# A change to a kernel

A Trainium2 kernel in raw Bass. Each change is traced through the code before it is run; then its result is given, and at the end why.

## The inputs

From the reference program:

~~~python
kernel_name = 'mk_prb_d2_jaxref_r4_91a37f'
~~~

The reference program's inputs, by name, type and shape:

~~~text
L0_attn_x: float32 [1, 4096, 256]
L0_attn_Wq: float32 [1024, 256]
L0_attn_Wk: float32 [1024, 256]
L0_attn_Wv: float32 [1024, 256]
L0_attn_Wo: float32 [256, 1024]
L0_attn_Wg: float32 [16, 256]
L0_attn_Wb: float32 [16, 256]
L0_attn_cq_w: float32 [1024, 1, 4]
L0_attn_cq_b: float32 [1024]
L0_attn_ck_w: float32 [1024, 1, 4]
L0_attn_ck_b: float32 [1024]
L0_attn_cv_w: float32 [1024, 1, 4]
L0_attn_cv_b: float32 [1024]
L0_ffn_router_w: float32 [16, 256]
L0_ffn_router_bias: float32 [16]
L0_ffn_up_proj: float32 [16, 256, 128]
L0_ffn_gate_proj: float32 [16, 256, 128]
L0_ffn_down_proj: float32 [16, 128, 256]
L0_ffn_sh_gate: float32 [256, 256]
L0_ffn_sh_up: float32 [256, 256]
L0_ffn_sh_down: float32 [256, 256]
L1_attn_Wq: float32 [256, 256]
L1_attn_bq: float32 [256]
L1_attn_Wk: float32 [256, 256]
L1_attn_bk: float32 [256]
L1_attn_Wv: float32 [256, 256]
L1_attn_bv: float32 [256]
L1_attn_Wo: float32 [256, 256]
L1_attn_bo: float32 [256]
L1_ffn_router_prob: float32 [4, 512, 4]
L1_ffn_norm_w: float32 [256]
L1_ffn_norm_b: float32 [256]
L1_ffn_q_w: float32 [256, 256]
L1_ffn_q_b: float32 [256]
L1_ffn_k_w: float32 [256, 256]
L1_ffn_k_b: float32 [256]
L1_ffn_v_w: float32 [256, 256]
L1_ffn_v_b: float32 [256]
L1_ffn_o_w: float32 [256, 256]
L1_ffn_o_b: float32 [256]
~~~

## The kernel

This version passes the check below. Parts that the changes do not touch are left out, as marked.

~~~python
from contextlib import ExitStack
import numpy as np
import concourse.bass as bass
from concourse import mybir
F32 = mybir.dt.float32
F16 = mybir.dt.float16
U32 = mybir.dt.uint32
ALU = mybir.AluOpType
ACT = mybir.ActivationFunctionType
AX = mybir.AxisListType
P = 128
T = 4096
D = 256
KC = D // P
NT = T // P
BLK = 512
NB = T // BLK
H0, KD = 16, 64
NPAIR = H0 * KD // P
C = 64
NCH = T // C
CPB = BLK // C
LEVELS = 6
TAPS = 4
NE, HID = 16, 128
# ... lines 26 to 30 left out
HF = 8
# ... lines 32 to 37 left out
def shape_constants():
    p = np.arange(P)
    half, s = p // C, p % C
# ... lines 41 to 50 left out
    couples = (s[:, None] // 2 == t[None, :] // 2) * (s[:, None] % 2 < 1) * (t[None, :] % 2 >= 1) * 1.0
    eye_c = (s[:, None] == t[None, :]).astype(float)
# ... lines 53 to 81 left out
def spread(ap, shape):
    return ap.to_broadcast(shape)
# ... lines 84 to 93 left out
def phase_norm_router(nc, g, ctx):
    def sb(name, shape, dt=F32):
        return ctx.enter_context(nc.sbuf_tensor(name, shape, dt))
    def ps(name, shape):
        return ctx.enter_context(nc.psum_tensor(name, shape, F32))
# ... lines 99 to 123 left out
    both = sb("both", [P, NT, NE])
# ... lines 125 to 162 left out
    cum_d, rows_d, sums_out = sem("cum_d"), sem("rows_d"), sem("sums_out")
# ... lines 164 to 304 left out
        po = nc.gpsimd
# ... lines 306 to 351 left out
    def _(pe):
        te = nc.tensor
        pe.wait_ge(w_in, 48)
        pe.wait_ge(g.const_in, 16)
        def products(i, odd):
# ... lines 357 to 401 left out
def phase_projections(nc, g, ctx):
    def sb(name, shape, dt=F32):
        return ctx.enter_context(nc.sbuf_tensor(name, shape, dt))
# ... lines 405 to 430 left out
    conv_in, scaled, cleared, zero_d, tiny_d, slots_out = sem("conv_in"), sem("scaled"), sem("cleared"), sem("zero"), sem("tiny"), sem("slots_out")
# ... lines 432 to 466 left out
        te = nc.tensor
# ... lines 468 to 529 left out
    def _(dve):
        v = nc.vector
        dve.wait_ge(conv_in, 32)
        v.tensor_scalar(conv_w[:, QUERIES], conv_w[:, QUERIES], KD ** -0.5, None, ALU.mult).then_inc(scaled, 1)
        v.tensor_scalar(conv_b[:, QUERIES], conv_b[:, QUERIES], KD ** -0.5, None, ALU.mult).then_inc(scaled, 1)
        dve.wait_ge(scaled, 2)
        dve.wait_ge(cleared, 1)
        def taps(j, n, p, h):
            dve.wait_ge(raw_d, j * NB + (h + 1) * (NB // HALVES))
            rows = conv_of(n, p)[:, h * HB:(h + 1) * HB]
            for tap in range(HALO):
                if tap:
                    dve.wait_ge(tap_d, (j * HALVES + h) * (HALO - 1) + tap)
                v.scalar_tensor_tensor(rows, raw[:, j % 2, tap + h * HB:tap + (h + 1) * HB], conv_w[:, n, p, tap:tap + 1], rows,
                                       ALU.mult, ALU.add).then_inc(tap_d if tap < HALO - 1 else done_d, 1)
        def scale_keys(p, q):
            piece = conv_k[:, p % 2, q * QB:(q + 1) * QB]
            dve.wait_ge(rec_d, p * QUARTERS + q + 1)
            v.scalar_tensor_tensor(piece, norm[:, q * QB:(q + 1) * QB], 1e12, piece, ALU.min, ALU.mult).then_inc(key_d, 1)
# ... lines 549 to 557 left out
    def _(pool):
        po = nc.gpsimd
        po.memset(zero[:], 0.0).then_inc(zero_d, 1)
        po.memset(tiny[:], 1e-30).then_inc(tiny_d, 1)
        po.memset(raw[:, :, 0:HALO], 0.0).then_inc(cleared, 1)
def phase_delta(nc, g, ctx):
    def sb(name, shape, dt=F32):
        return ctx.enter_context(nc.sbuf_tensor(name, shape, dt))
    def ps(name, banks=1):
        return ctx.enter_context(nc.psum_tensor(name, [P, NPAIR, banks * C], F32))
# ... lines 568 to 571 left out
    def sem2(name):
        return [sem(f"{name}{x}") for x in range(2)]
    W = [P, NPAIR, C]
    NL = LEVELS - 1
# ... lines 576 to 578 left out
    k_t, q_t = kq_t[:, 0], kq_t[:, 1]
    v_t = sb("v_t", [P, 2, NPAIR, 2, C])
    sums = sb("sums", [P, 2, NPAIR, C])
    sums_k = sb("sums_k", [P, 2, NPAIR, C])
# ... lines 583 to 597 stand in the diff
    u = sb("u", W)
    state = sb("state", W)
    state_dec = sb("state_dec", W)
# ... lines 601 to 608 stand in the diff
    rows_in = [sem(f"rows_in{r}") for r in range(2)]
    scattered = [sem(f"scattered{r}") for r in range(2)]
    place_d = sem("place")
    wo_in, cleared = sem("wo_in"), sem("cleared")
    old_d, res_d, ress_d, w_d, u_d, o_d, ocp_d = (sem(s) for s in ("old", "res", "ress", "w", "u", "o", "ocp"))
    new_d, sdec_d, state_d = (sem(s) for s in ("new", "sdec", "state"))
    proj_d, tok_d = sem("proj"), sem("tok")
# ... lines 616 to 622 stand in the diff
    def over_pairs(ap):
        return spread(ap.unsqueeze(1), W)
    B32 = C // 2
    SAME, OTHER = range(2)
    def blocks_of(h):
        to = (1 - h) * C
        for a in range(2):
            for b in range(2):
                yield (slice(h * C + b * B32, h * C + (b + 1) * B32), slice(a * B32, (a + 1) * B32),
                       slice(to + a * B32, to + (a + 1) * B32), slice(b * B32, (b + 1) * B32))
    def half_of(h):
        return slice(h * C, (h + 1) * C)
    class Couple:
        def __init__(self, c):
# ... lines 637 to 642 stand in the diff
            self.previous = [c * 2 + x - 1 for x in range(2)]
            self.older = [c * 2 + x - 3 for x in range(2)]
            self.filled = (c // 2 + 1) * 16
            self.emptied = c // 2 * 32
            self.ring = [self.odd * 2 + x for x in range(2)]
    def couple(c):
        return Couple(c) if 0 <= c <= LAST else None
    def couples(one):
# ... lines 651 to 654 left out
    def _(sp):
        def load_sums(dst, n, swapped, done):
            for x in range(2):
                for h in range(2):
                    half = 1 - h if swapped else h
                    sp.dma_start(dst[half * C:(half + 1) * C, x].rearrange("p n t -> p (n t)"),
                                 spread(g.sums_d[bass.ds(n.chunk[x], 1), h, :], [C, NPAIR * C])).then_inc(done[n.odd], 16)
# ... lines 662 to 664 left out
        def one(post, pre, ahead):
# ... lines 666 to 671 left out
            if ahead.c > 1:
                for x in range(2):
                    sp.wait_ge(kr_d[x], ahead.before)
                    sp.wait_ge(kg_d[x], ahead.before)
            load("k", k_t, ahead).then_inc(k_in[ahead.odd], 16)
            if ahead.c > 1:
                for x in range(2):
                    sp.wait_ge(kq_d[x], ahead.before)
# ... lines 680 to 694 left out
        couples(one)
# ... lines 696 to 698 left out
    def _(pe):
        te = nc.tensor
        def product(p, h, out, to, lhs, rhs, start=True, stop=True, shared=False):
            return te.matmul(out[half_of(h if to == SAME else 1 - h), p, :], lhs(p, half_of(h)), rhs(p, half_of(h)), start=start, stop=stop,
                             skip_group_check=shared)
        def of(buffer, r=None):
            if r is None:
                return lambda p, hs: buffer[hs, p, :]
            return lambda p, hs: buffer[hs, r, p, :]
        def of_couple(buffer, r):
            return lambda p, hs: buffer[hs, r // 2, p, r % 2, :]
        def of_const(name):
            return lambda p, hs: g.c(name)[hs, :]
        def wait_keys(n, x):
            pe.wait_ge(k_in[n.odd], n.filled)
            pe.wait_ge(q_in[n.odd], n.filled)
            if x == 0:
                if n.c > 1:
                    pe.wait_ge(ress_d, n.ended[1] - 4)
                    pe.wait_ge(state_d, n.ended[1] - 3)
                if n.c > 0:
                    pe.wait_ge(upper_d[1], n.last)
                    pe.wait_ge(att_d[1], n.last)
            else:
                pe.wait_ge(upper_d[0], n.now)
                pe.wait_ge(att_d[0], n.now)
        def keys(n, x):
            key = of_couple(k_t, n.ring[x])
# ... lines 727 to 752 stand in the diff
            if x == 1:
                pe.wait_ge(ress_d, n.ended[0])
            elif pre is not None:
                pe.wait_ge(upper_d[1], pre.now)
# ... lines 757 to 778 stand in the diff
            pe.wait_ge(old_d, n.ended[x])
            pe.wait_ge(att_d[x], n.now)
            pe.wait_ge(u_d, n.ended[x])
        def new_outputs(n, x):
            return lambda p, h: product(p, h, p_o, OTHER, of(u), of(qk, n.ring[x]), start=False, stop=p == NPAIR - 1, shared=True)
        def wait_new(n, x, pre):
            pe.wait_ge(rows_d[x], n.now)
            pe.wait_ge(u_d, n.ended[x])
            if x == 1:
                pe.wait_ge(state_d, n.ended[1])
            elif pre is not None:
                pe.wait_ge(upper_d[1], pre.now)
                pe.wait_ge(att_d[1], pre.now)
        def new_state(n, x):
            return lambda p, h: product(p, h, p_n, OTHER, of(k_row, x), of(u))
        def project(n, pairs):
            out = p_u[:].rearrange("p n t -> p (n t)")
            if pairs[0] == 0:
                pe.wait_ge(wo_in, 16)
                pe.wait_ge(ocp_d, n.ended[1])
            for p in pairs:
# ... lines 800 to 929 stand in the diff
                act.wait_ge(kg_d[x], n.last)
                act.wait_ge(qg_d[x], n.last)
            act.wait_ge(sums_k_in[n.odd], n.filled * SUM_LOADS)
            a.activation(grow[:, x, :, 1:], sums_k[:, x], ACT.Exp).then_inc(grow_d[x], 1)
        def related(n, x):
            act.wait_ge(min_d[x], n.now)
            gaps = rel[:, n.ring[x], :, 1:]
            a.activation(gaps, gaps, ACT.Exp).then_inc(rel_d[x], 1)
        def keep_values(n, x, h):
            if h == 0:
                if n.c > 0:
                    act.wait_ge(ress_d, n.previous[x])
                act.wait_ge(vt_d[x], n.now)
            for from_p, from_t, to_p, to_t in blocks_of(h):
# ... lines 944 to 998 stand in the diff
        v = nc.vector
        v.memset(state[:], 0.0).then_inc(state_d, 1)
        masks = g.c("doublings").rearrange("p (n t) -> p n t", n=NL)
# ... lines 1002 to 1015 stand in the diff
                dve.wait_ge(val_d[0], n.now)
            elif n.c > 0:
                dve.wait_ge(val_d[1], n.last)
            v.transpose(v_turned[:], v_t[:, n.odd, :, x, :]).then_inc(vt_d[x], 1)
        def residual(n, x):
            dve.wait_ge(w_d, n.begun[x])
            dve.wait_ge(val_d[x], n.now)
            dve.wait_ge(res_d, n.ended[x])
            v.tensor_tensor(resid[:], v_row[:, x], p_r, ALU.subtract).then_inc(ress_d, 1)
        def attention(n, x):
            r = n.ring[x]
            if n.c > 1:
                dve.wait_ge(o_d, n.older[x])
            dve.wait_ge(rel_d[x], n.now)
            dve.wait_ge(kq_d[x], n.now)
            v.tensor_tensor(qk[:, r], p_kq[:, :, C:2 * C], rel[:, r, :, 1:], ALU.mult).then_inc(att_d[x], 1)
        def take_updates(n, x):
            dve.wait_ge(new_d, n.begun[x])
            dve.wait_ge(o_d, n.begun[x])
            dve.wait_ge(w_d, n.ended[x])
            v.tensor_tensor(u[:], p_u[:], per_pair(g.beta, n.chunk[x]), ALU.mult).then_inc(u_d, 1)
        def take_state(n, x):
# ... lines 1038 to 1118 stand in the diff
                pool.wait_ge(att_d[x], n.before)
                pool.wait_ge(relb_d[x], n.before)
                pool.wait_ge(rows_d[x], n.before)
            pool.wait_ge(sums_in[n.odd], n.filled * SUM_LOADS)
            po.tensor_tensor(gaps, sums[:, x], per_pair(g.cum, n.chunk[x]), ALU.subtract).then_inc(diff_d[x], 1)
            pool.wait_ge(diff_d[x], n.now)
            po.tensor_tensor(gaps, gaps, over_pairs(g.c("future")), ALU.add).then_inc(min_d[x], 1)
        def grow_keys(n, x):
            if n.c > 0:
                pool.wait_ge(res_d, n.previous[x])
            pool.wait_ge(grow_d[x], n.now)
            pool.wait_ge(k_in[n.odd], n.filled)
            po.tensor_tensor(k_g[:, x], k_t[:, n.odd, :, x, :], grow[:, x, :, 0:C], ALU.mult).then_inc(kg_d[x], 1)
        def grow_queries(n, x):
            if n.c > 0:
                pool.wait_ge(o_d, n.previous[x])
            pool.wait_ge(grow_d[x], n.now)
            pool.wait_ge(q_in[n.odd], n.filled)
            po.tensor_tensor(q_g[:, x], q_t[:, n.odd, :, x, :], grow[:, x, :, 1:], ALU.mult).then_inc(qg_d[x], 1)
        def decay_state(n, x):
            pool.wait_ge(grow_d[x], n.now)
# ... lines 1140 to 1158 stand in the diff
            po.tensor_copy(place[:, n.odd, :], g.slot[:, bass.ds(n.c, 1), :].rearrange("p a k -> p (a k)")).then_inc(place_d, 1)
            wait_each(pool, (place_d, n.now), (rows_in[n.odd], n.filled))
            for k in range(TOPK):
                po.indirect_dma_start(g.slots_d[:, :], bass.IndirectOffsetOnAxis(ap=place[:, n.odd, k:k + 1], axis=0),
                                      rows[:, n.odd, :], None).then_inc(scattered[n.odd], 16)
        def one(post, pre, ahead):
# ... lines 1165 to 1184 stand in the diff
                minus_eye(ahead, 0)
                first_inverse(ahead, 0)
                minus_eye(ahead, 1)
                first_inverse(ahead, 1)
        couples(one)
def phase_experts(nc, g, ctx):
    def sb(name, shape, dt=F32):
        return ctx.enter_context(nc.sbuf_tensor(name, shape, dt))
# ... lines 1193 to 1209 left out
    banks = [ctx.enter_context(nc.psum_tensor(f"e_bank{n}", [P, BLK], F32)) for n in range(8)]
# ... lines 1211 to 1224 left out
    def _(sp):
# ... lines 1226 to 1232 left out
        for c in range(KC):
            for half, w in ((slice(0, HID), "gate_p"), (slice(HID, 2 * HID), "up_w")):
# ... lines 1235 to 1248 left out
        te = nc.tensor
# ... lines 1250 to 1375 left out
def phase_second_norm(nc, g, ctx):
    def sb(name, shape, dt=F32):
        return ctx.enter_context(nc.sbuf_tensor(name, shape, dt))
    def ps(name):
        return ctx.enter_context(nc.psum_tensor(name, [P, 512], F32))
# ... lines 1381 to 1419 left out
        ps(n) for n in ("ps_xn", "ps_z", "ps_kv", "ps_q", "ps_qk", "ps_v", "ps_sum"))
    w_in, ready, pad_out = sem("w_in"), sem("ready"), sem("pad_out")
    cleared = sem("cleared")
    x_d = [sem(f"x_in{r}") for r in range(2)]
    routed_in = [sem(f"routed_in{r}") for r in range(2)]
    half_d, routed_d, x1_d, st1_d, mv1_d, ve1_d, rs1_d, xn1_d, st2_d, mv2_d, ve2_d, rs2_d, z_d = (
        sem(n) for n in ("half", "routed", "x1", "st1", "mv1", "ve1", "rs1", "xn1", "st2", "mv2", "ve2", "rs2", "z"))
# ... lines 1427 to 1488 left out
        po = nc.gpsimd
# ... lines 1490 to 1533 left out
    def _(pe):
        te = nc.tensor
        pe.wait_ge(w_in, 16 * LOADS)
        def turn(b):
# ... lines 1538 to 1582 left out
        def one(ahead, a, b, c, d):
            if d is not None:
                sums(d)
            if c is not None:
                linear(c)
                nested_values(c)
            if b is not None:
                turn(b)
            if c is not None:
                nested_queries_keys(c)
# ... lines 1593 to 1626 left out
        def one(ahead, a, b, c, d):
            if c is not None:
                key_exp(c)
            if d is not None:
                low(d)
            if c is not None:
                query_exp(c)
            if b is not None:
                keep_turned(b)
            if c is not None:
                high(c)
        steps(act, one)
    @block.vector
    def _(dve):
# ... lines 1641 to 1651 left out
        def residual(a):
# ... lines 1653 to 1725 left out
def phase_attention(nc, g, ctx):
    def sb(name, shape, dt=F32):
        return ctx.enter_context(nc.sbuf_tensor(name, shape, dt))
# ... lines 1729 to 1738 left out
    VW = 2 * DF
# ... lines 1740 to 1742 left out
    NMAX = 2 * SUB * KB
# ... lines 1744 to 1752 left out
    keys = sb("keys", [P, HF, T], F16)
# ... lines 1754 to 1778 left out
    p_o = ctx.enter_context(nc.psum_tensor("p_o", [P, BLK], F32))
    p_f = ctx.enter_context(nc.psum_tensor("p_f", [P, BLK], F32))
    w_in, cleared, ready = sem("w_in"), sem("cleared"), sem("ready")
# ... lines 1782 to 1785 left out
    o_d, num_d, inv_d, attn_d = sem("o"), sem("num"), sem("inv"), sem("attn")
# ... lines 1787 to 1800 left out
    def max_step(k):
        hh, rest = divmod(k, NMAX // 2)
# ... lines 1803 to 1826 left out
        def one(b, before):
            sp.wait_ge(nums_d, b * KC)
            sp.dma_start(lin_q[:], g.lin_q_d[:, :, bass.ds(b * BLK, BLK)].rearrange("c p t -> p c t")).then_inc(lq_in, 16)
            for p in range(HP):
                sp.wait_ge(s_d, (b * HP + p + 1) * NKT)
                load_queries(b + 1, p)
                if p == 0:
                    if before is not None:
                        store(before)
                    sp.wait_ge(out_d, b * SUB)
                    sp.dma_start(base[:], g.base_d[bass.ds(b * BLK, BLK), :].rearrange("(s p) d -> p s d", p=P)).then_inc(base_in, 16)
# ... lines 1838 to 1842 left out
        po = nc.gpsimd
# ... lines 1844 to 1884 left out
    def _(pe):
        te = nc.tensor
        def max_product(n, p, k):
            hh, sub, kb = max_step(k)
# ... lines 1889 to 1902 left out
        def values(n, p, j, hh):
# ... lines 1904 to 1907 left out
            product = te.matmul(p_o[64 * hh:64 * hh + VW, :], g.v_one[:, j, p, hh:hh + 2, :].rearrange("p a d -> p (a d)"), prob[:, j % 2, hh, :],
# ... lines 1909 to 1983 left out
        for hh in range(2):
# ... lines 1985 to 2016 left out
    def _(dve):
        v = nc.vector
        def max_reduce(n, k):
            hh, sub, kb = max_step(k)
# ... lines 2021 to 2085 left out
        last = NB * HP - 1
# ... lines 2087 to 2100 left out
def build(nc, shapes):
# ... lines 2102 to 2113 left out
    with ExitStack() as whole:
        def sb(name, shape, dt=F32):
            return whole.enter_context(nc.sbuf_tensor(name, shape, dt))
# ... lines 2117 to 2121 left out
        g.beta = sb("beta", [P, NCH, NPAIR])
# ... lines 2123 to 2130 left out
        with ExitStack() as until_sum:
            def sb3(name, shape):
                return until_sum.enter_context(nc.sbuf_tensor(name, shape, F32))
# ... lines 2134 to 2198 left out
~~~

## The check

Each version is built for the chip and then run in the instruction-level simulator with its race detector on. The run must end, and the outputs must be finite and agree with the reference within bounds. A version can fail by a data race, a semaphore race, a deadlock, NaN or inf, wrong values, a read of memory that it has not written, or a refusal by the build. The simulator fills memory that was never written with NaN and refuses most reads of bytes that still belong to an earlier tile.

## Change 1, to the kernel above

~~~diff
--- before.py
+++ after.py
@@ -583,15 +583,17 @@
     wo = sb("wo", [P, NPAIR, D])
     grow = sb("grow", [P, 2, NPAIR, C + 1])
     rel = sb("rel", [P, 4, NPAIR, C + 1])
-    upper = sb("upper", [P, 4, NPAIR, C])
+    upper = [sb(f"upper{x}", W) for x in range(2)]
     k_g, q_g = (sb(n, [P, 2, NPAIR, C]) for n in ("k_g", "q_g"))
     v_turned = sb("v_turned", W)
     v_row = sb("v_row", [P, 2, NPAIR, C])
     qk = sb("qk", [P, 4, NPAIR, C])
-    inv = [sb(f"inv{x}", W) for x in range(2)]
+    both = [sb(f"both{x}", [P, NPAIR, 2 * C]) for x in range(2)]
     inv_half = [sb(f"inv_half{x}", W) for x in range(2)]
     inv_low = [sb(f"inv_low{x}", W) for x in range(2)]
+    turned = [sb(f"turned{x}", W) for x in range(2)]
     step = [sb(f"step{x}", W) for x in range(2)]
+    step_last = [sb(f"step_last{x}", W) for x in range(2)]
     inv_fin = [sb(f"inv_fin{x}", W) for x in range(2)]
     k_row = sb("k_row", [P, 2, NPAIR, C])
     resid = sb("resid", W)
@@ -601,8 +603,7 @@
     o_t = sb("o_t", [P, NPAIR, 2, C])
     rows = sb("rows", [P, 2, D])
     place = sb("place", [P, 2, TOPK], U32)
-    p_pre = [ps(f"pd_pre{x}") for x in range(2)]
-    p_low = [ps(f"pd_low{x}") for x in range(2)]
+    p_both = [ps(f"pd_both{x}", 2) for x in range(2)]
     p_o, p_u, p_kq = ps("pd_o"), ps("pd_u"), ps("pd_kq", 2)
     p_r, p_n = (p_kq[:, b * NPAIR // 2:(b + 1) * NPAIR // 2, :].rearrange("p n (a t) -> p (n a) t", t=C) for b in range(2))
     sums_in, sums_k_in, k_in, q_in, v_in = ([sem(f"{n}_in{r}") for r in range(2)] for n in ("sums", "sums_k", "k", "q", "v"))
@@ -616,7 +617,7 @@
     diff_d, min_d, grow_d, rel_d, relb_d, qg_d, kg_d = (sem2(s) for s in ("diff", "min", "grow", "rel", "relb", "qg", "kg"))
     kq_d, kr_d, rows_d, upper_d, minus_d, att_d, inv1_d, vt_d, val_d = (
         sem2(s) for s in ("kq", "kr", "rows", "upper", "minus", "att", "inv1", "vt", "val"))
-    half_d, step_d, lowc_d, upmm_d, up_d = (sem2(s) for s in ("half", "step", "lowc", "upmm", "up"))
+    first_d, turn_d, step_d, last_d, upmm_d, up_d = (sem2(s) for s in ("first", "turn", "step", "last", "upmm", "up"))
     g.used_sems = sems
     def per_pair(t, c):
         return spread(t[:, bass.ds(c, 1), :].rearrange("p a n -> p (a n)").unsqueeze(2), W)
@@ -637,6 +638,8 @@
             self.c, self.odd = c, c % 2
             self.now, self.last, self.before = c + 1, c, c - 1
             self.level = [c * NL + n for n in range(NL + 1)]
+            self.masked = [c * (NL - 1) + n for n in range(NL)]
+            self.made = [c * (NL + 1) + n for n in range(NL + 2)]
             self.chunk = [c * 2 + x for x in range(2)]
             self.begun = [c * 2 + x for x in range(2)]
             self.ended = [c * 2 + x + 1 for x in range(2)]
@@ -727,26 +730,31 @@
             return lambda p, h: product(p, h, p_kq, OTHER, key, lambda p, hs: kq_t[hs, :, n.odd, p, x, :])
         def wait_key_rows(n, x):
             if x == 0:
-                pe.wait_ge(ocp_d, n.begun[0])
+                pe.wait_ge(ocp_d, n.begun[0] - 1 if n.c > 0 else 0)
             else:
-                pe.wait_ge(rows_d[0], n.now)
+                pe.wait_ge(u_d, n.ended[0])
         def key_rows(n, x):
-            return lambda p, h: product(p, h, p_o, OTHER, of_couple(k_t, n.ring[x]), of_const("eye_c"))
-        def wait_half(n, x, k):
-            if k == 1:
-                pe.wait_ge(minus_d[x], n.now)
-            pe.wait_ge(lowc_d[x], n.level[k])
-        def half(n, x):
-            return lambda p, h: product(p, h, p_pre[x], SAME, of(upper, n.ring[x]), of(inv_low[x]))
-        def wait_up(n, x, k):
+            return lambda p, h: product(p, h, p_o if x == 0 else p_u, OTHER, of_couple(k_t, n.ring[x]), of_const("eye_c"))
+        def wait_start(n, x):
+            pe.wait_ge(first_d[x], n.now)
+            pe.wait_ge(minus_d[x], n.now)
+            pe.wait_ge(up_d[x], n.made[0])
+        def start_factor(n, x):
+            return lambda p, h: te.matmul(p_both[x][half_of(h), p, 0:C], inv_low[x][half_of(h), p, :], upper[x][half_of(h), p, :],
+                                          start=True, stop=True)
+        def wait_double(n, x, k):
             if k == 1:
                 pe.wait_ge(inv1_d[x], n.now)
-                pe.wait_ge(up_d[x], n.level[0])
+            if k < NL:
+                pe.wait_ge(step_d[x], n.masked[k])
             else:
-                pe.wait_ge(up_d[x], n.level[k - 1])
-            pe.wait_ge(step_d[x], n.level[k])
-        def up(n, x, k):
-            return lambda p, h: product(p, h, p_low[x], SAME, of(step[x]), of(inv_half[x] if k == NL else inv[x]))
+                pe.wait_ge(last_d[x], n.now)
+            pe.wait_ge(up_d[x], n.made[k])
+        def double(n, x, k):
+            if k < NL:
+                return lambda p, h: te.matmul(p_both[x][half_of(h), p, :], step[x][half_of(h), p, :], both[x][half_of(h), p, :], start=True, stop=True)
+            return lambda p, h: te.matmul(p_both[x][half_of(h), p, C:2 * C], step_last[x][half_of(h), p, :], inv_half[x][half_of(h), p, :],
+                                          start=True, stop=True)
         def wait_residual(n, x, pre):
             pe.wait_ge(kg_d[x], n.now)
             pe.wait_ge(state_d, n.ended[x])
@@ -757,22 +765,21 @@
                 pe.wait_ge(att_d[1], pre.now)
         def residual(n, x):
             return lambda p, h: product(p, h, p_r, OTHER, of(k_g, x), of(state))
-        def wait_old(n, x):
+        def wait_old(n, x, pre):
             pe.wait_ge(qg_d[x], n.now)
             pe.wait_ge(state_d, n.ended[x])
-            if x == 0:
-                pe.wait_ge(rows_d[1], n.now)
-            else:
-                pe.wait_ge(ocp_d, n.begun[1])
+            pe.wait_ge(ocp_d, n.begun[x])
+            if x == 1 and pre is not None:
+                pe.wait_ge(rows_d[0], pre.now)
         def old_outputs(n, x):
             return lambda p, h: product(p, h, p_o, SAME, of(state), of(q_g, x), start=p == 0, stop=False, shared=True)
         def wait_updates(n, x):
-            pe.wait_ge(up_d[x], n.level[NL])
+            pe.wait_ge(up_d[x], n.made[NL + 1])
             pe.wait_ge(ress_d, n.ended[x])
             if x == 0:
                 pe.wait_ge(tok_d, n.last)
             else:
-                pe.wait_ge(u_d, n.begun[1])
+                pe.wait_ge(rows_d[1], n.now)
         def updates(n, x):
             return lambda p, h: product(p, h, p_u, SAME, of(inv_fin[x]), of(resid))
         def wait_outputs(n, x):
@@ -800,130 +807,139 @@
                 last = te.matmul(out[:, 0:D], o_t[:, p].rearrange("p x t -> p (x t)"), wo[:, p, :], start=p == 0, stop=p == NPAIR - 1)
             if pairs[-1] == NPAIR - 1:
                 last.then_inc(proj_d, 1)
-        def over_heads(*products):
-            last = [None] * len(products)
+        def over_heads(one_product):
             for p in range(NPAIR):
                 for h in range(2):
-                    for i, one_product in enumerate(products):
-                        if one_product is not None:
-                            last[i] = one_product(p, h)
+                    last = one_product(p, h)
             return last
-        def halves(n, x, k):
-            wait_half(n, x, k)
-            over_heads(half(n, x))[0].then_inc(half_d[x], 1)
-        def one(post, pre, ahead):
-            if post is not None:
-                wait_residual(post, 0, pre)
-                wait_old(post, 0)
-                old, res = over_heads(old_outputs(post, 0), residual(post, 0))
+        def side_by_side(diagonal, crossing):
+            for p in range(NPAIR):
+                for h in range(2):
+                    a, b = diagonal(p, h), crossing(p, h)
+            return a, b
+        def long_beside_short(long, short):
+            for p in range(NPAIR):
+                for h in range(2):
+                    a = long(p, h)
+                    if p < NPAIR // 2:
+                        for hh in range(2):
+                            b = short(2 * p + h, hh)
+            return a, b
+        def starts(n, x):
+            wait_start(n, x)
+            over_heads(start_factor(n, x)).then_inc(upmm_d[x], 1)
+        def doubles(n, x, k):
+            wait_double(n, x, k)
+            over_heads(double(n, x, k)).then_inc(upmm_d[x], 1)
+        def inverse_alone(n, ahead):
+            for x in range(2):
+                starts(n, x)
+            for k in range(1, NL - 1):
+                for x in range(2):
+                    doubles(n, x, k)
+            wait_key_rows(n, 0)
+            over_heads(key_rows(n, 0)).then_inc(kr_d[0], 1)
+            for x in range(2):
+                doubles(n, x, NL - 1)
+            for x in range(2):
+                wait_double(n, x, NL)
+                wait_keys(ahead, x)
+                keyed, made = long_beside_short(keys(ahead, x), double(n, x, NL))
+                made.then_inc(upmm_d[x], 1)
+                keyed.then_inc(kq_d[x], 1)
+        def state_alone(n):
+            for x in range(2):
+                wait_residual(n, x, None)
+                wait_old(n, x, None)
+                old, res = side_by_side(old_outputs(n, x), residual(n, x))
                 old.then_inc(old_d, 1)
                 res.then_inc(res_d, 1)
-            if pre is not None:
-                halves(pre, 0, 1)
-                halves(pre, 1, 1)
-            if post is not None:
-                wait_updates(post, 0)
-                over_heads(updates(post, 0))[0].then_inc(w_d, 1)
-            if pre is not None:
-                wait_up(pre, 0, 1)
-                over_heads(up(pre, 0, 1))[0].then_inc(upmm_d[0], 1)
-                wait_up(pre, 1, 1)
-            if post is not None:
-                wait_new(post, 0, pre)
-            raised, new = over_heads(up(pre, 1, 1) if pre is not None else None, new_state(post, 0) if post is not None else None)
-            if pre is not None:
-                raised.then_inc(upmm_d[1], 1)
-            if post is not None:
-                new.then_inc(new_d, 1)
-            if pre is not None:
-                halves(pre, 0, 2)
-                halves(pre, 1, 2)
-                wait_up(pre, 0, 2)
-            if post is not None:
-                wait_residual(post, 1, pre)
-            raised, res = over_heads(up(pre, 0, 2) if pre is not None else None, residual(post, 1) if post is not None else None)
-            if pre is not None:
-                raised.then_inc(upmm_d[0], 1)
-            if post is not None:
-                res.then_inc(res_d, 1)
-            if pre is not None:
-                wait_up(pre, 1, 2)
-            if post is not None:
-                wait_outputs(post, 0)
-            raised, out = over_heads(up(pre, 1, 2) if pre is not None else None, new_outputs(post, 0) if post is not None else None)
-            if pre is not None:
-                raised.then_inc(upmm_d[1], 1)
-            if post is not None:
-                out.then_inc(o_d, 1)
-            if pre is not None:
-                halves(pre, 0, 3)
-            if post is not None:
-                wait_updates(post, 1)
-                over_heads(updates(post, 1))[0].then_inc(w_d, 1)
-            if pre is not None:
-                halves(pre, 1, 3)
-            if post is not None:
-                wait_old(post, 1)
-                wait_new(post, 1, pre)
-                old, new = over_heads(old_outputs(post, 1), new_state(post, 1))
-                old.then_inc(old_d, 1)
-                new.then_inc(new_d, 1)
-            if pre is not None:
-                wait_up(pre, 0, 3)
-            if post is not None:
-                wait_outputs(post, 1)
-            raised, out = over_heads(up(pre, 0, 3) if pre is not None else None, new_outputs(post, 1) if post is not None else None)
-            if pre is not None:
-                raised.then_inc(upmm_d[0], 1)
-            if post is not None:
-                out.then_inc(o_d, 1)
-            if pre is not None:
-                wait_up(pre, 1, 3)
-            if ahead is not None:
-                wait_keys(ahead, 0)
-            raised, keyed = over_heads(up(pre, 1, 3) if pre is not None else None, keys(ahead, 0) if ahead is not None else None)
-            if pre is not None:
-                raised.then_inc(upmm_d[1], 1)
-            if ahead is not None:
-                keyed.then_inc(kq_d[0], 1)
-            if pre is not None:
-                halves(pre, 0, 4)
-                halves(pre, 1, 4)
-                wait_up(pre, 0, 4)
-                wait_key_rows(pre, 0)
-                raised, turned = over_heads(up(pre, 0, 4), key_rows(pre, 0))
-                raised.then_inc(upmm_d[0], 1)
-                turned.then_inc(kr_d[0], 1)
-            if post is not None:
-                project(post, range(0, NPAIR // 2))
-            if pre is not None:
-                wait_up(pre, 1, 4)
-            if ahead is not None:
-                wait_keys(ahead, 1)
-            raised, keyed = over_heads(up(pre, 1, 4) if pre is not None else None, keys(ahead, 1) if ahead is not None else None)
-            if pre is not None:
-                raised.then_inc(upmm_d[1], 1)
-            if ahead is not None:
-                keyed.then_inc(kq_d[1], 1)
-            if pre is not None:
-                halves(pre, 0, 5)
-                halves(pre, 1, 5)
-            if post is not None:
-                project(post, range(NPAIR // 2, NPAIR))
-            if pre is not None:
-                wait_up(pre, 0, 5)
-                wait_key_rows(pre, 1)
-                raised, turned = over_heads(up(pre, 0, 5), key_rows(pre, 1))
-                raised.then_inc(upmm_d[0], 1)
-                turned.then_inc(kr_d[1], 1)
-                wait_up(pre, 1, 5)
-                over_heads(up(pre, 1, 5))[0].then_inc(upmm_d[1], 1)
+                wait_updates(n, x)
+                over_heads(updates(n, x)).then_inc(w_d, 1)
+                if x == 0:
+                    wait_key_rows(n, 1)
+                    over_heads(key_rows(n, 1)).then_inc(kr_d[1], 1)
+                wait_new(n, x, None)
+                over_heads(new_state(n, x)).then_inc(new_d, 1)
+                wait_outputs(n, x)
+                over_heads(new_outputs(n, x)).then_inc(o_d, 1)
+            project(n, range(NPAIR))
+        def together(post, pre, ahead):
+            wait_residual(post, 0, pre)
+            wait_old(post, 0, pre)
+            old, res = side_by_side(old_outputs(post, 0), residual(post, 0))
+            old.then_inc(old_d, 1)
+            res.then_inc(res_d, 1)
+            starts(pre, 0)
+            wait_updates(post, 0)
+            over_heads(updates(post, 0)).then_inc(w_d, 1)
+            starts(pre, 1)
+            doubles(pre, 0, 1)
+            wait_double(pre, 1, 1)
+            wait_key_rows(post, 1)
+            made, turned_keys = long_beside_short(double(pre, 1, 1), key_rows(post, 1))
+            made.then_inc(upmm_d[1], 1)
+            turned_keys.then_inc(kr_d[1], 1)
+            wait_double(pre, 0, 2)
+            wait_new(post, 0, pre)
+            made, new = long_beside_short(double(pre, 0, 2), new_state(post, 0))
+            made.then_inc(upmm_d[0], 1)
+            new.then_inc(new_d, 1)
+            wait_double(pre, 1, 2)
+            wait_outputs(post, 0)
+            made, out = long_beside_short(double(pre, 1, 2), new_outputs(post, 0))
+            made.then_inc(upmm_d[1], 1)
+            out.then_inc(o_d, 1)
+            wait_double(pre, 0, 3)
+            wait_residual(post, 1, pre)
+            made, res = long_beside_short(double(pre, 0, 3), residual(post, 1))
+            made.then_inc(upmm_d[0], 1)
+            res.then_inc(res_d, 1)
+            wait_double(pre, 1, 3)
+            wait_key_rows(pre, 0)
+            made, turned_keys = long_beside_short(double(pre, 1, 3), key_rows(pre, 0))
+            made.then_inc(upmm_d[1], 1)
+            turned_keys.then_inc(kr_d[0], 1)
+            wait_updates(post, 1)
+            over_heads(updates(post, 1)).then_inc(w_d, 1)
+            doubles(pre, 0, 4)
+            wait_old(post, 1, pre)
+            wait_new(post, 1, pre)
+            old, new = side_by_side(old_outputs(post, 1), new_state(post, 1))
+            old.then_inc(old_d, 1)
+            new.then_inc(new_d, 1)
+            wait_double(pre, 1, 4)
+            wait_outputs(post, 1)
+            made, out = long_beside_short(double(pre, 1, 4), new_outputs(post, 1))
+            made.then_inc(upmm_d[1], 1)
+            out.then_inc(o_d, 1)
+            for x in range(2):
+                wait_double(pre, x, NL)
+                if ahead is not None:
+                    wait_keys(ahead, x)
+                    keyed, made = long_beside_short(keys(ahead, x), double(pre, x, NL))
+                    made.then_inc(upmm_d[x], 1)
+                    keyed.then_inc(kq_d[x], 1)
+                else:
+                    over_heads(double(pre, x, NL)).then_inc(upmm_d[x], 1)
+                project(post, range(x * NPAIR // 2, (x + 1) * NPAIR // 2))
+        def one(post, pre, ahead):
+            if pre is None and post is None:
+                for x in range(2):
+                    wait_keys(ahead, x)
+                    over_heads(keys(ahead, x)).then_inc(kq_d[x], 1)
+            elif post is None:
+                inverse_alone(pre, ahead)
+            elif pre is None:
+                state_alone(post)
+            else:
+                together(post, pre, ahead)
         pe.wait_ge(g.const_in, 16)
         couples(one)
     @block.scalar
     def _(act):
         a = nc.scalar
-        act.wait_ge(cleared, 2)
+        act.wait_ge(cleared, 4)
         def grown(n, x):
             if n.c > 0:
                 act.wait_ge(sdec_d, n.previous[x])
@@ -944,55 +960,68 @@
                 last = a.activation(v_row[to_p, x, :, to_t], v_turned[from_p, :, from_t], ACT.Copy)
             if h == 1:
                 last.then_inc(val_d[x], 1)
-        def keep_inverse(n, x, k):
-            act.wait_ge(upmm_d[x], n.level[k])
-            if k < NL:
-                act.wait_ge(lowc_d[x], n.level[k + 1])
-            a.activation(inv_half[x][:] if k == NL - 1 else inv[x][:], p_low[x][:], ACT.Copy).then_inc(up_d[x], 1)
-        def keep_last_inverse(n, x):
+        def keep_factor(n, x):
+            act.wait_ge(upmm_d[x], n.made[1])
+            a.activation(both[x][:, :, 0:C], p_both[x][:, :, 0:C], ACT.Copy).then_inc(up_d[x], 1)
+        def keep_both(n, x, k):
+            act.wait_ge(upmm_d[x], n.made[k + 1])
+            a.activation(both[x][:], p_both[x][:], ACT.Copy).then_inc(up_d[x], 1)
+        def keep_half(n, x):
+            act.wait_ge(upmm_d[x], n.made[NL])
+            a.activation(inv_half[x][:], p_both[x][:, :, C:2 * C], ACT.Copy).then_inc(up_d[x], 1)
+        def last_step(n, x):
+            act.wait_ge(turn_d[x], n.level[NL])
+            for h in range(2):
+                last = a.activation(step_last[x][h * C + B32:(h + 1) * C, :, 0:B32], turned[x][h * C:h * C + B32, :, B32:C], ACT.Copy, scale=-1.0)
+            last.then_inc(last_d[x], 1)
+        def keep_inverse(n, x):
             if n.c > 0:
                 act.wait_ge(w_d, n.previous[x])
-            act.wait_ge(upmm_d[x], n.level[NL])
-            a.activation(inv_fin[x][:], p_low[x][:], ACT.Copy).then_inc(up_d[x], 1)
+            act.wait_ge(upmm_d[x], n.made[NL + 1])
+            a.activation(inv_fin[x][:], p_both[x][:, :, C:2 * C], ACT.Copy).then_inc(up_d[x], 1)
         def keep_outputs(n, x):
             act.wait_ge(proj_d, n.last)
             act.wait_ge(o_d, n.ended[x])
             a.activation(o_t[:, :, x, :], p_o[:], ACT.Copy).then_inc(ocp_d, 1)
         def one(post, pre, ahead):
             if pre is not None:
+                keep_factor(pre, 0)
                 grown(pre, 0)
+                keep_factor(pre, 1)
             if ahead is not None:
                 related(ahead, 0)
             if pre is not None:
-                for x in range(2):
-                    keep_inverse(pre, x, 1)
+                keep_both(pre, 0, 1)
+                keep_both(pre, 1, 1)
+                grown(pre, 1)
+                keep_both(pre, 0, 2)
+            if post is not None:
+                keep_outputs(post, 0)
+            if pre is not None:
+                keep_both(pre, 1, 2)
+                keep_both(pre, 0, 3)
+                keep_both(pre, 1, 3)
             if ahead is not None:
                 related(ahead, 1)
             if pre is not None:
-                grown(pre, 1)
-                for x in range(2):
-                    keep_inverse(pre, x, 2)
-            if post is not None:
-                keep_outputs(post, 0)
-            if pre is not None:
-                keep_inverse(pre, 0, 3)
+                keep_half(pre, 0)
+                last_step(pre, 0)
             if post is not None:
                 keep_outputs(post, 1)
             if pre is not None:
+                keep_half(pre, 1)
+                last_step(pre, 1)
                 keep_values(pre, 0, 0)
-                keep_inverse(pre, 1, 3)
+                keep_inverse(pre, 0)
                 keep_values(pre, 0, 1)
-                keep_inverse(pre, 0, 4)
                 keep_values(pre, 1, 0)
-                keep_inverse(pre, 1, 4)
-                keep_values(pre, 1, 1)
+                keep_inverse(pre, 1)
             if post is not None:
                 act.wait_ge(proj_d, post.now)
                 a.activation(g.attn_tok[:, bass.ds(post.c, 1), :].rearrange("p a d -> p (a d)"),
                              p_u[:].rearrange("p n t -> p (n t)")[:, 0:D], ACT.Copy).then_inc(tok_d, 1)
             if pre is not None:
-                for x in range(2):
-                    keep_last_inverse(pre, x)
+                keep_values(pre, 1, 1)
         couples(one)
     @block.vector
     def _(dve):
@@ -1002,14 +1031,13 @@
         def take_upper(n, x):
             dve.wait_ge(kq_d[x], n.now)
             dve.wait_ge(relb_d[x], n.now)
-            up = upper[:, n.ring[x]]
-            v.tensor_tensor(up, p_kq[:, :, 0:C], up, ALU.mult).then_inc(upper_d[x], 1)
+            v.tensor_tensor(upper[x][:], p_kq[:, :, 0:C], upper[x][:], ALU.mult).then_inc(upper_d[x], 1)
         def take_rows(n, x):
             if n.c > 0:
                 dve.wait_ge(new_d, n.previous[x])
             dve.wait_ge(rel_d[x], n.now)
             dve.wait_ge(kr_d[x], n.now)
-            v.tensor_tensor(k_row[:, x], p_o[:], spread(rel[:, n.ring[x], :, C:C + 1], W), ALU.mult).then_inc(rows_d[x], 1)
+            v.tensor_tensor(k_row[:, x], (p_o if x == 0 else p_u)[:], spread(rel[:, n.ring[x], :, C:C + 1], W), ALU.mult).then_inc(rows_d[x], 1)
         def turn_values(n, x):
             dve.wait_ge(v_in[n.odd], n.filled)
             if x == 1:
@@ -1038,81 +1066,80 @@
             dve.wait_ge(sdec_d, n.ended[x])
             dve.wait_ge(new_d, n.ended[x])
             v.tensor_tensor(state[:], state_dec[:], p_n, ALU.add).then_inc(state_d, 1)
-        def mask_step(n, x, k):
+        def turn_first(n, x):
+            dve.wait_ge(upmm_d[x], n.made[0])
+            dve.wait_ge(inv1_d[x], n.now)
+            v.transpose(inv_low[x][:], both[x][:, :, C:2 * C]).then_inc(first_d[x], 1)
+        def turn(n, x, k):
+            dve.wait_ge(upmm_d[x], n.made[k])
             if k == 1:
-                dve.wait_ge(upmm_d[x], n.level[0])
-            dve.wait_ge(half_d[x], n.level[k])
-            v.tensor_tensor(step[x][:], p_pre[x][:], over_pairs(masks[:, k - 1, :]), ALU.mult).then_inc(step_d[x], 1)
-        def turn_first(n, x):
-            dve.wait_ge(half_d[x], n.level[0])
-            dve.wait_ge(inv1_d[x], n.now)
-            v.transpose(inv_low[x][:], inv[x][:]).then_inc(lowc_d[x], 1)
-        def turn_low(n, x, k):
-            dve.wait_ge(upmm_d[x], n.level[k])
-            v.transpose(inv_low[x][:], p_low[x][:]).then_inc(lowc_d[x], 1)
+                dve.wait_ge(last_d[x], n.last)
+            v.transpose(turned[x][:], p_both[x][:, :, 0:C]).then_inc(turn_d[x], 1)
+        def mask(n, x, k):
+            dve.wait_ge(turn_d[x], n.level[k])
+            v.tensor_tensor(step[x][:], turned[x][:], over_pairs(masks[:, k - 1, :]), ALU.mult).then_inc(step_d[x], 1)
         def one(post, pre, ahead):
             if post is not None:
                 residual(post, 0)
             if pre is not None:
-                mask_step(pre, 0, 1)
-                mask_step(pre, 1, 1)
+                turn_first(pre, 1)
+                turn(pre, 0, 1)
+                mask(pre, 0, 1)
             if post is not None:
                 take_updates(post, 0)
             if pre is not None:
-                turn_low(pre, 0, 1)
-                turn_low(pre, 1, 1)
+                turn(pre, 1, 1)
+                mask(pre, 1, 1)
+                turn(pre, 0, 2)
+                mask(pre, 0, 2)
+                turn(pre, 1, 2)
+                mask(pre, 1, 2)
             if post is not None:
+                if pre is None:
+                    take_rows(post, 1)
                 take_state(post, 0)
             if pre is not None:
-                mask_step(pre, 0, 2)
-                mask_step(pre, 1, 2)
-                turn_low(pre, 0, 2)
+                turn(pre, 0, 3)
+                mask(pre, 0, 3)
+                turn(pre, 1, 3)
+                mask(pre, 1, 3)
             if post is not None:
                 residual(post, 1)
+                if pre is not None:
+                    take_rows(post, 1)
             if pre is not None:
-                turn_low(pre, 1, 2)
-                mask_step(pre, 0, 3)
+                turn(pre, 0, 4)
+                mask(pre, 0, 4)
+                take_rows(pre, 0)
             if post is not None:
                 take_updates(post, 1)
             if pre is not None:
-                mask_step(pre, 1, 3)
+                turn(pre, 1, 4)
+                mask(pre, 1, 4)
+                turn(pre, 0, 5)
             if post is not None:
                 take_state(post, 1)
             if pre is not None:
-                turn_low(pre, 0, 3)
                 turn_values(pre, 0)
-                turn_low(pre, 1, 3)
+                turn(pre, 1, 5)
             if ahead is not None:
                 take_upper(ahead, 0)
-            if pre is not None:
-                mask_step(pre, 0, 4)
-                mask_step(pre, 1, 4)
-            if ahead is not None:
                 attention(ahead, 0)
             if pre is not None:
-                turn_low(pre, 0, 4)
-                take_rows(pre, 0)
                 turn_values(pre, 1)
-                turn_low(pre, 1, 4)
             if ahead is not None:
                 take_upper(ahead, 1)
-            if pre is not None:
-                mask_step(pre, 0, 5)
-                mask_step(pre, 1, 5)
-            if ahead is not None:
                 attention(ahead, 1)
                 turn_first(ahead, 0)
-            if pre is not None:
-                take_rows(pre, 1)
-            if ahead is not None:
-                turn_first(ahead, 1)
         couples(one)
     @block.gpsimd
     def _(pool):
         po = nc.gpsimd
         po.memset(grow[:], 1.0).then_inc(cleared, 1)
         po.memset(rel[:], 0.0).then_inc(cleared, 1)
-        pool.wait_ge(cleared, 2)
+        for x in range(2):
+            po.tensor_copy(step_last[x][:], over_pairs(g.c("eye_c"))).then_inc(cleared, 1)
+        pool.wait_ge(cleared, 4)
         def decays(n, x):
             gaps = rel[:, n.ring[x], :, 1:]
             if n.c > 1:
@@ -1140,19 +1167,19 @@
             pool.wait_ge(state_d, n.ended[x])
             po.tensor_tensor(state_dec[:], state[:], spread(grow[:, x, :, C:C + 1], W), ALU.mult).then_inc(sdec_d, 1)
         def scale_rel(n, x):
-            if n.c > 1:
-                pool.wait_ge(half_d[x], n.level[0] - NL)
+            if n.c > 0:
+                pool.wait_ge(upmm_d[x], n.made[0] - NL)
+                pool.wait_ge(inv1_d[x], n.last)
             pool.wait_ge(rel_d[x], n.now)
-            po.tensor_tensor(upper[:, n.ring[x]], rel[:, n.ring[x], :, 0:C], per_pair(g.beta, n.chunk[x]), ALU.mult).then_inc(relb_d[x], 1)
+            po.tensor_tensor(upper[x][:], rel[:, n.ring[x], :, 0:C], per_pair(g.beta, n.chunk[x]), ALU.mult).then_inc(relb_d[x], 1)
         def minus_eye(n, x):
             pool.wait_ge(upper_d[x], n.now)
-            up = upper[:, n.ring[x]]
-            po.tensor_tensor(up, up, over_pairs(g.c("eye_c")), ALU.subtract).then_inc(minus_d[x], 1)
+            po.tensor_tensor(upper[x][:], upper[x][:], over_pairs(g.c("eye_c")), ALU.subtract).then_inc(minus_d[x], 1)
         def first_inverse(n, x):
             if n.c > 0:
-                pool.wait_ge(upmm_d[x], n.level[0] - 1)
+                pool.wait_ge(upmm_d[x], n.made[0] - 1)
             pool.wait_ge(minus_d[x], n.now)
-            po.tensor_tensor(inv[x][:], upper[:, n.ring[x]], over_pairs(g.c("couples")), ALU.mult).then_inc(inv1_d[x], 1)
+            po.tensor_tensor(both[x][:, :, C:2 * C], upper[x][:], over_pairs(g.c("couples")), ALU.mult).then_inc(inv1_d[x], 1)
         def scatter(n):
             if n.c > 1:
                 pool.wait_ge(scattered[n.odd], n.emptied)
@@ -1165,20 +1192,22 @@
             if post is not None:
                 decay_state(post, 0)
             if ahead is not None:
-                for x in range(2):
-                    decays(ahead, x)
+                decays(ahead, 0)
+            if pre is not None:
+                grow_keys(pre, 0)
+            if ahead is not None:
                 scale_rel(ahead, 0)
             if post is not None:
                 decay_state(post, 1)
             if pre is not None:
-                grow_keys(pre, 0)
                 grow_queries(pre, 0)
+                grow_keys(pre, 1)
+            if ahead is not None:
+                decays(ahead, 1)
+            if post is not None:
+                scatter(post)
             if ahead is not None:
                 scale_rel(ahead, 1)
-            if pre is not None:
-                grow_keys(pre, 1)
-            if post is not None:
-                scatter(post)
             if pre is not None:
                 grow_queries(pre, 1)
             if ahead is not None:
~~~

### Trace

1. The hunks in diff order.
- Buffers: `upper` goes from 4 ring slots to two tensors. `inv` becomes `both` [128, 8, 128], and `turned` and `step_last` are new.
- PSUM: `p_pre` and `p_low` become `p_both`, two tensors made by `ps(..., 2)`.
- Semaphores: `half_d` and `lowc_d` go; `first_d`, `turn_d` and `last_d` come. `masked` steps by 4 and `made` by 6 per couple.
- PE: `start_factor` and `double` replace `half` and `up`. Key rows of x=1 move to `p_u`. The order is rebuilt in `together`, `inverse_alone` and `state_alone`.
- ACT: `keep_factor`, `keep_both`, `keep_half`, `last_step`, `keep_inverse`; `cleared` is awaited at 4.
- DVE: `turn` and `mask`; `take_rows` reads `p_o` or `p_u`.
- Pool: two `step_last` copies, a new order, and new waits in `scale_rel` and `first_inverse`.

2. Space. `ps(name, 2)` gives 8 × 128 × 4 = 4096 B, two banks. Two of these are 4 banks, `p_o` and `p_u` add 2, `p_kq` adds 2: 8 of 8, as before. Each matmul writes at most 512 B at a multiple of 512 B, so none crosses a bank. SBUF grows by 4 + 4 + 4 − 4 = 8 KiB per partition; the total cannot be formed.

3. The algebra. `inv_low` holds the block-transposed X, so `start_factor` gives F = X·M. `double` multiplies [F | X] by the masked F, and F' = step·F stays X'·M. Levels 1 to 4 lie inside 32×32 blocks, where the DVE transpose is a true transpose. For level 5, `turned[h*C:h*C+32, :, 32:64]` is the transposed top-right block, and `last_step` puts it in the bottom-left with scale −1 over an eye. The masks' signs are on left-out lines; the form fits if they carry −1.

4. Counts. `upmm_d` gains one in `starts` and five in doubles: 6 = NL+1. `up_d` gains factor 1, both 3, half 1, inverse 1: 6. `step_d` gains 4, `turn_d` 5, `last_d` 1. For couple 0, double 1 waits for `up_d` 1 and `step_d` 1; double 4 for 4 and 4; double 5 for 5 and `last_d` 1. Couple 1 starts at `up_d` 6. These agree.

5. `step_last` initial data. Pool copies `eye_c` twice, and `cleared` reaches 4 with the two memsets. ACT waits for 4 before touching any of it. Pool reads the constants with no local wait; the first phase's PE has `pe.wait_ge(g.const_in, 16)`, but the boundary between phases is left out, so nothing is concluded.

6. Does `turned` or `step` get overwritten early? `turn(k+1)` waits for `upmm_d` made[k+1], which PE raises after waiting for `step_d` masked[k]. Turn 1 of the next couple waits for `last_d`. Both are covered. `first_inverse` waits for made[0]−1, the previous double 4, the last reader of `both`.

7. `p_u` and `p_o`. In `together`, updates(post,0) → `u_d` → key_rows(post,1) → `rows_d[1]` → updates(post,1), each awaited. key_rows(pre,0) needs `ocp_d` ≥ 2c−1, met by keep_outputs(post,0); old_outputs(post,1) then waits for `rows_d[0]` at pre.now. After `inverse_alone` the first old_outputs has no direct `rows_d[0]` wait, but `att_d[1]` at pre.now comes from a later DVE instruction, and the DVE queue is strict FIFO. The accumulation pair old/new in `p_o` has no other start between.

8. Is there a cycle? `grown(pre,1)` on ACT waits for decay_state(post,1), which needs take_state(post,0), which needs new_state beside double(pre,0,2). That needs only keep_both(pre,0,1), issued earlier on ACT. Pool's grow_keys(pre,1) needs residual(post,1) beside double(pre,0,3), needing keep_both(pre,0,2), issued before ACT's related(ahead,1). SP's wait for `kr_d[1]` of post needs double(pre,1,1), which depends on no load of ahead. At c=0, the keys of couple 1, x=1 wait for `att_d[0]`, and DVE reaches that without needing double 5 of x=1. No cycle shows.

9. `long_beside_short` covers short pairs 2p+h for p<4: 0 to 7, each with both halves. Every product is issued, and the last one carries the increment.

10. Removed waits. The old ACT copy had `if k < NL: act.wait_ge(lowc_d[x], n.level[k + 1])`, which put the copy of `p_low[x]` after the DVE transpose of the same bank. The old data flow did not otherwise need that value. What replaces it? ACT: `act.wait_ge(upmm_d[x], n.made[1])`, then a read of `p_both[x][:, :, 0:C]`. DVE: `dve.wait_ge(upmm_d[x], n.made[k])` with k=1, then `v.transpose(turned[x][:], p_both[x][:, :, 0:C])`.

11. With couple 0, x=0: `starts` takes `upmm_d[0]` to 1, and both engines are released by it. DVE's other wait is `last_d[x]` ≥ 0. ACT waits for no `turn_d` before `keep_factor`, and DVE waits for no `up_d`. The accesses cover all 128 partitions and both banks. At `upmm_d[0]` = 2, `keep_both(…,1)` and `turn(…,2)` meet again; 3 and 4 repeat it. At 5, `keep_half` reads columns 64:128 and `turn(…,5)` columns 0:64 of each pair, still in the same banks.

12. Are two reads harmless? The Trainium skill's PSUM page says ScalarE and VectorE reading one bank × quadrant at once raise `PSUM_COLLISION`, reads against reads included, and return wrong data. PE's later waits for both `step_d` and `up_d` protect its write, but order neither reader against the other. The suspicion stays open on every couple.

13. Weighing. Counts, algebra, buffer reuse and progress hold as printed. The remaining fault is the unordered ACT and DVE pair on `p_both[x]`, first met after the first `starts`. The forecast is a PSUM bank conflict, reported as a data race. The doubt is whether the detector counts a read against a read; if it does not, the version should pass.

Verdict before the run: it fails with a data race (chance of passing: 45 in 100).

### Result

The version failed with a data race.

~~~text
PsumBankConflict: PSUM bank conflict (core 0): DVE READ(pd_both0) and the earlier Activation READ(pd_both0) both use PSUM bank 0, partitions 0-31, and nothing orders them: the earlier instruction is Activation instruction #567 and engine DVE is only synchronized with Activation instructions through #566.
Prior Instruction I-19933 : ACT Activation wait:S[d_upmm0]>=1 out=[dt.float32@both0_set:[[1024, 128], [128, 8], [1, 64]]] in=[dt.float32@pd_both0_set:[[1024, 128], [128, 8], [1, 64]], 0, 1, 0] func=ActivationFunctionType.Copy  update:S[d_up0]++1
Current Instruction I-22309 : DVE StreamTranspose wait:S[d_last0]>=0 out=[dt.float32@turned0_set:[[512, 128], [1, 512]]] in=[dt.float32@pd_both0_set:[[1024, 128], [128, 8], [1, 64]]]  update:S[d_turn0]++1
~~~

## Trying a fix

Steps 10 to 12 already found this. In the message, Activation instruction #567 is the `keep_factor` read, released by `d_upmm0` >= 1. The DVE StreamTranspose is `turn(0, 0, 1)`, whose shown wait is only `d_last0` >= 0. Both use bank 0 of `pd_both0`. Each copy that shares a product with a `turn` must wait for its `turn_d`, for both x.

~~~diff
--- before.py
+++ after.py
@@ -963,10 +963,13 @@
         def keep_factor(n, x):
             act.wait_ge(upmm_d[x], n.made[1])
+            act.wait_ge(turn_d[x], n.level[1])
             a.activation(both[x][:, :, 0:C], p_both[x][:, :, 0:C], ACT.Copy).then_inc(up_d[x], 1)
         def keep_both(n, x, k):
             act.wait_ge(upmm_d[x], n.made[k + 1])
+            act.wait_ge(turn_d[x], n.level[k + 1])
             a.activation(both[x][:], p_both[x][:], ACT.Copy).then_inc(up_d[x], 1)
         def keep_half(n, x):
             act.wait_ge(upmm_d[x], n.made[NL])
+            act.wait_ge(turn_d[x], n.level[NL])
             a.activation(inv_half[x][:], p_both[x][:, :, C:2 * C], ACT.Copy).then_inc(up_d[x], 1)
         def last_step(n, x):
~~~

The five turns of a couple raise `turn_d` to `level[1]` through `level[5]`, so every shared product is read by DVE, then ACT. `keep_inverse` has no matching turn. The new risk is a cycle, since ACT now waits behind DVE's row, state and value work. Each of those needs only earlier ACT copies; `take_rows(pre, 0)` needs `keep_outputs(post, 0)`, issued before `keep_both(pre, 1, 3)`. No space changes. A hidden second fault, or one on left-out lines, is the main doubt. Chance of passing: 83 in 100.

The patched version passed the check.

The run confirms that the added waits clear the message and that the reordered engines make progress; the patched version was not run on a chip. The patch cures the fault: each ACT copy now comes after the DVE transpose of the same product, and so also behind the DVE work queued before that transpose. The forecast's "needs only earlier ACT copies" is false: `take_rows` also waits for `rel_d`, raised by an ACT Exp. No hunk was tested alone.

## Why change 1 failed

The Trainium skill's PSUM page decides the case: two engines may not use one bank × quadrant at once, reads against reads included. By that page a chip raises `PSUM_COLLISION`, and colliding readers mostly get wrong data, whenever the reads overlap. Before the change, `act.wait_ge(lowc_d[x], n.level[k + 1])` ordered the ACT copy of `p_low[x]` after the DVE transpose of it; the new copies had no such wait.

The trace in hindsight. The forecast before the run was right. Steps 10 to 12 decided it: the lost `lowc_d` wait, both engines released at `upmm_d[0]` = 1, and the rule on reads.

Step 8 is false in "That needs only keep_both(pre,0,1)": `double(pre, 0, 2)` also waits for `step_d[0]` at `n.masked[2]`, raised by DVE's `mask(pre, 0, 2)`. The race stands regardless. Step 2 is false in "Each matmul writes at most 512 B at a multiple of 512 B": `double` at k = NL writes 256 B at an offset of 256 B within each pair's 512 B, and `project` writes 256 columns, 1024 B, of `p_u`. Its conclusion holds, since none of these crosses a 2 KiB bank.

The result settles step 13's doubt: the detector counts a read against a read. The patched version ran to the end with right values, which bears out step 8's finding of no cycle, even with the added waits. It also fits step 3's condition on the mask signs, which rest on left-out lines.

To carry over. When a rewrite drops a semaphore between ScalarE and VectorE, check every pair of their accesses to one PSUM bank × quadrant, reads against reads included: a wait for the producer alone leaves two readers unordered, and either order between them is enough.
